# A change to a kernel

A Trainium2 kernel in Tile for eight cores. Each change is traced through the code before it is run; then its result is given, and at the end why.

## The inputs

From the reference program:

~~~python
kernel_name = 'mk_prb_d2_jaxref_r8_cb4391'
~~~

The reference program's inputs, by name, type and shape, before any split over the cores:

~~~text
L0_attn_x: bfloat16 [2, 1024, 128]
L0_attn_ln_w: bfloat16 [128]
L0_attn_ln_b: bfloat16 [128]
L0_attn_qkv_w: bfloat16 [384, 128]
L0_attn_qkv_b: bfloat16 [384]
L0_attn_out_w: bfloat16 [128, 128]
L0_attn_out_b: bfloat16 [128]
L0_ffn_gate_w: bfloat16 [128, 64]
L0_ffn_gate_b: bfloat16 [64]
L0_ffn_w1: bfloat16 [64, 128, 512]
L0_ffn_b1: bfloat16 [64, 512]
L0_ffn_w2: bfloat16 [64, 512, 128]
L0_ffn_b2: bfloat16 [64, 128]
L1_attn_W_rvk: bfloat16 [384, 128]
L1_attn_W_out: bfloat16 [128, 128]
L1_attn_time_decay: bfloat16 [128]
L1_attn_time_first: bfloat16 [128]
L1_ffn_Wg: bfloat16 [128, 8]
L1_ffn_W1: bfloat16 [8, 128, 256]
L1_ffn_b1: bfloat16 [8, 256]
L1_ffn_W2: bfloat16 [8, 256, 128]
L1_ffn_b2: bfloat16 [8, 128]
~~~

## The kernel

This version passes the check below. Parts that the changes do not touch are left out, as marked.

~~~python
import numpy as np
import ml_dtypes
import concourse.bass as bass
from concourse import mybir
F32 = mybir.dt.float32
BF = mybir.dt.bfloat16
I32 = mybir.dt.int32
AF = mybir.ActivationFunctionType
OP = mybir.AluOpType
AX = mybir.AxisListType
GROUPS = [list(range(8))]
LN2 = 0.6931471805599453
def input_shard_spec():
    e8 = ("core_a", "core_b", "hbm")
    return {
        "L0_ffn_w1": (e8, None, None),
        "L0_ffn_b1": (e8, None),
        "L0_ffn_w2": (e8, None, None),
        "L0_ffn_b2": (e8, None),
    }
def _consts():
    r = np.arange(128)
    ident = np.eye(128)
# ... lines 24 to 30 stand in the diff
        for s0 in range(16):
            for s1 in range(16):
                if (s0 // 2) ^ (4 * b) < (s1 // 2) ^ (4 * b):
# ... lines 34 to 47 stand in the diff
        cf[:, 12 + v] = (r // 8) % 4 == v
    cf[:, 16:] = np.arange(256)[None, :]
    c8 = np.zeros((8, 512 + 1024), np.float32)
    for e in range(8):
        c8[e, 0:512] = np.arange(512) % 8 == e
        c8[e, 512:] = np.arange(1024) // 128 == e
    c8 = c8.astype(ml_dtypes.bfloat16)
    ct = np.zeros((8, 16), np.float32)
    for me in range(8):
        for q in range(8):
            if q // 4 == me // 4 and q < me:
# ... lines 59 to 73 stand in the diff
    d_io = nc.inline_tensor(io_np, "k_io")
    d_wt = nc.inline_tensor(wt_np, "k_wt")
    with tc.sbuf_pool(name="sb", bufs=1) as sb, \
            tc.sbuf_pool(name="wk", bufs=2) as wk, \
            tc.sbuf_pool(name="ep", bufs=3) as ep, \
            tc.psum_pool(name="pS", bufs=2) as pS, \
            tc.psum_pool(name="pO", bufs=1) as pO, \
            tc.psum_pool(name="pM", bufs=3) as pM:
        def st(shape, dt, name):
            return sb.tile(shape, dt, name=name)
        def ps1(shape=(128, 512), dt=F32):
            return pM.tile(list(shape), dt, name="m", tag="m")
        def ps2():
            return pS.tile([128, 1024], F32, name="S", tag="S")
        pid = nc.sync.partition_id()
        bat = pid // 4
        xs = st([128, 18, 128], BF, "xs")
        cb = st([128, 512], BF, "cb")
        S.dma_start(out=cb[:], in_=d_cb[:, :])
        qw = st([128, 3, 128], BF, "qw")
        S.dma_start(out=qw[:], in_=ins["L0_attn_qkv_w"].rearrange("(a p) d -> p a d", p=128))
        nc.sync.dma_start(out=xs[:, 0:8, :].rearrange("p (a j) d -> p a (j d)", j=2),
                          in_=xf[bass.ds(bat * 1024, 1024), :].rearrange("(a p j) d -> p a (j d)", p=128, j=2))
        nc.sync.dma_start(out=xs[:, 8:10, :], in_=xf[bass.ds(pid * 256, 256), :].rearrange("(h p) d -> p h d", p=128))
        nc.sync.dma_start(out=xs[:, 10:18, :].rearrange("p (a j) d -> p a (j d)", j=2),
                          in_=xf[bass.ds((1 - bat) * 1024, 1024), :].rearrange("(a p j) d -> p a (j d)", p=128, j=2))
        qbr = st([1, 384], BF, "qbr")
        S.dma_start(out=qbr[:], in_=ins["L0_attn_qkv_b"][:].unsqueeze(0))
        S.preload_act_table_set("natural_log_exp_and_others")
        lnw = st([128, 2], BF, "lnw")
        gw = st([128, 72], BF, "gw")
        qb = st([128, 1], BF, "qb")
        gbb = st([128, 72], BF, "gbb")
        cf = st([128, 272], F32, "cf")
        with nc.allow_non_contiguous_dma(reason="small parameter vectors"):
            G.dma_start(out=lnw[:, 0:1], in_=ins["L0_attn_ln_w"][:].unsqueeze(1))
            G.dma_start(out=lnw[:, 1:2], in_=ins["L0_attn_ln_b"][:].unsqueeze(1))
            G.dma_start(out=gw[:, 0:64], in_=ins["L0_ffn_gate_w"][:, :])
            G.dma_start(out=cf[:], in_=d_cf[:, :])
            nc.sync.dma_start(out=gw[:, 64:72], in_=ins["L0_ffn_gate_w"][:, bass.ds(pid * 8, 8)])
            nc.sync.dma_start(out=gbb[:, 64:72], in_=ins["L0_ffn_gate_b"][bass.ds(pid * 8, 8)].unsqueeze(0).to_broadcast([128, 8]))
            G.dma_start(out=gbb[:, 0:64], in_=ins["L0_ffn_gate_b"][:].unsqueeze(0).to_broadcast([128, 64]))
            G.dma_start(out=qb[:], in_=ins["L0_attn_qkv_b"][256:384].unsqueeze(1))
        wt = st([128, 128], BF, "wt")
# ... lines 118 to 126 stand in the diff
        nc.sync.dma_start(out=w1[:], in_=ins["L0_ffn_w1"].rearrange("e d h -> d e h"))
        w2 = st([128, 8, 4, 128], BF, "w2")
        nc.sync.dma_start(out=w2[:].rearrange("p e t d -> p e (t d)"),
                          in_=ins["L0_ffn_w2"].rearrange("e (p t) d -> p e (t d)", p=128))
        b1 = st([8, 512], BF, "b1")
        nc.sync.dma_start(out=b1[:], in_=ins["L0_ffn_b1"][:, :])
        b2 = st([8, 128], BF, "b2")
        nc.sync.dma_start(out=b2[:], in_=ins["L0_ffn_b2"][:, :])
        ow = st([128, 128], BF, "ow")
        nc.sync.dma_start(out=ow[:], in_=ins["L0_attn_out_w"][:, :])
        obb = st([128, 128], BF, "obb")
        nc.sync.dma_start(out=obb[:], in_=ins["L0_attn_out_b"][:].unsqueeze(0).to_broadcast([128, 128]))
        rw = st([128, 3, 128], BF, "rw")
        nc.sync.dma_start(out=rw[:], in_=ins["L1_attn_W_rvk"].rearrange("(a p) d -> p a d", p=128))
        row = st([128, 128], BF, "row")
        nc.sync.dma_start(out=row[:], in_=ins["L1_attn_W_out"][:, :])
        tdf = st([128, 2], BF, "tdf")
        with nc.allow_non_contiguous_dma(reason="small parameter vectors"):
            nc.sync.dma_start(out=tdf[:, 0:1], in_=ins["L1_attn_time_decay"][:].unsqueeze(1))
            nc.sync.dma_start(out=tdf[:, 1:2], in_=ins["L1_attn_time_first"][:].unsqueeze(1))
        wg = st([128, 8], BF, "wg")
        nc.sync.dma_start(out=wg[:], in_=ins["L1_ffn_Wg"][:, :])
# ... lines 149 to 152 left out
                          in_=ins["L1_ffn_W2"].rearrange("e (p t) d -> p e (t d)", p=128))
        mb1 = st([8, 256], BF, "mb1")
        nc.sync.dma_start(out=mb1[:], in_=ins["L1_ffn_b1"][:, :])
        mb2 = st([1, 1024], BF, "mb2")
        nc.sync.dma_start(out=mb2[:], in_=ins["L1_ffn_b2"].rearrange("e d -> (e d)").unsqueeze(0))
        ct = st([128, 16], F32, "ct")
        nc.sync.dma_start(out=ct[:], in_=d_ct[bass.ds(pid, 1), :].to_broadcast([128, 16]))
        ident = cb[:, 0:128]
        blk8 = cb[:, 128:256]
        us = cb[:, 256:384]
        ones = cb[:, 384:512]
        ind_e = c8[:, 0:512]
        sel8 = c8[:, 512:1536]
        epsc = st([128, 4], F32, "epsc")
# ... lines 167 to 172 stand in the diff
                V.bn_stats(s6[:, i, :], x_ap[:, i, :])
            mean = st([128, n], F32, name + "m")
            dm = st([128, n], F32, name + "d")
            v = st([128, n], F32, name + "v")
            V.tensor_tensor(dm[:], s6[:, :, 1], s6[:, :, 4], op=OP.subtract)
            V.tensor_tensor(mean[:], s6[:, :, 1], s6[:, :, 4], op=OP.add)
            V.tensor_tensor(v[:], s6[:, :, 2], s6[:, :, 5], op=OP.add)
            V.scalar_tensor_tensor(dm[:], dm[:], 32.0, dm[:], op0=OP.mult, op1=OP.mult)
            V.tensor_tensor(v[:], v[:], dm[:], op=OP.add)
            V.tensor_scalar(mean[:], mean[:], 0.5, None, op0=OP.mult)
            return mean, v
        def rstd(v, n, name, scale=1.0 / 128, eps=0):
            t = st([128, n], F32, name + "l")
            r = st([128, n], F32, name + "r")
# ... lines 187 to 215 stand in the diff
            T.matmul(u, lhsT=qbr[0:1, w * 128:(w + 1) * 128], rhs=ones[0:1, 0:1].to_broadcast([1, n]), start=True, stop=False)
            T.matmul(u, lhsT=wqT[:, w, :], rhs=src, start=False, stop=True)
            sq = st([128, n], BF, name + "sq")
            S.activation(sq[:], u, AF.Square)
            T.matmul(ss, lhsT=blk8, rhs=sq[:], start=True, stop=True)
            lg = st([128, n], F32, name + "lg")
            S.activation(lg[:], ss, AF.Ln, scale=65536.0)
            rn = st([128, n], F32, name + "rn")
            S.activation(rn[:], lg[:], AF.Exp, scale=-0.5, bias=epsc[:, 2:3])
            V.scalar_tensor_tensor(dst, rn[:], 1e12, u, op0=OP.min, op1=OP.mult)
        qT = st([128, 256], BF, "qT")
        qk_norm(qT[:], 0, hT[:, 1024:1280], 256, "q")
        kT = st([128, 1024], BF, "kT")
        qm = st([128, 2, 4, 128], BF, "qm")
        for v in range(4):
            V.tensor_scalar(qm[:, :, v, :], qT[:].rearrange("p (h t) -> p h t", h=2), cf[:, 12 + v:13 + v], None, op0=OP.mult)
        v9 = st([128, 8, 16, 9], BF, "v9")
# ... lines 233 to 288 stand in the diff
        V.scalar_tensor_tensor(gc[:], pg[:, 0:72], -1.0 / 128, gw[:], op0=OP.mult, op1=OP.add)
        gch = st([128, 72], BF, "gch")
        V.tensor_copy(gch[:], gc[:])
# ... lines 292 to 299 stand in the diff
                T.matmul(pl[:, i * 72:(i + 1) * 72], lhsT=xT[:, i0 + i, :], rhs=gch[:], start=True, stop=False)
# ... lines 301 to 441 stand in the diff
        G.memset(Pf[:, 0:1], -1.0e38)
        G.memset(Af[:, 0:1], 0.0)
        G.memset(Bf[:, 0:1], 0.0)
        M0 = st([128, 256], F32, "M0")
        N0 = st([128, 256], F32, "N0")
        D0 = st([128, 256], F32, "D0")
        SG = st([128, 256], F32, "SG")
        MR = st([128, 256], F32, "MR")
        x1m = st([128, 2, 128], F32, "x1m")
        def layer1(half):
            lo, hi = half * 128, half * 128 + 128
            O3 = obuf[half].rearrange("p (h d) -> p h d", d=9)
            rd = wk.tile([128, 16], F32, name="rd")
            V.reciprocal(rd[:], O3[:, :, 8])
            on = wk.tile([128, 128], BF, name="on")
            V.tensor_tensor(on[:].rearrange("p (h d) -> p h d", d=8), O3[:, :, 0:8], rd[:].unsqueeze(2).to_broadcast([128, 16, 8]), op=OP.mult)
            pt = ps1([128, 1024], BF)
            T.transpose(pt[:, 0:128], on[:], ident)
            onT = wk.tile([128, 128], BF, name="onT")
            V.tensor_copy(onT[:], pt[:, 0:128])
            px = ps1()
            for r in range(8):
                T.matmul(px[:, 0:128], lhsT=ident, rhs=rcv[:, r, lo:hi], start=(r == 0), stop=False)
            T.matmul(px[:, 0:128], lhsT=onT[:], rhs=owT, start=False, stop=True)
            x1 = wk.tile([128, 128], F32, name="x1")
            V.tensor_tensor(x1[:], px[:, 0:128], base[:, half, :], op=OP.add)
# ... lines 468 to 472 left out
            S.activation(lv[:], mv[:, 1:2], AF.Ln, bias=epsc[:, 0:1])
            rs = wk.tile([128, 1], F32, name="rs")
            S.activation(rs[:], lv[:], AF.Exp, scale=-0.5)
            xn1 = wk.tile([128, 128], F32, name="xn1")
            V.tensor_scalar(xn1[:], x1[:], mv[:, 0:1], rs[:, 0:1], op0=OP.subtract, op1=OP.mult)
            pt2 = ps1()
            T.transpose(pt2[:, 0:128], xn1[:], identf[:])
# ... lines 480 to 482 left out
            S.copy(xnTf[:], pt2[:, 0:128])
            pr = ps1()
            for a in range(3):
                T.matmul(pr[:, a * 128:(a + 1) * 128], lhsT=wT[:, 1 + a, :], rhs=xnT[:], start=True, stop=True)
            T.matmul(pr[:, 384:392], lhsT=xnTf[:], rhs=wgf[:], start=True, stop=True)
# ... lines 488 to 490 left out
            V.tensor_tensor_scan(Pf[:, lo + 1:hi + 1], wB[:], k_, Pf[:, lo:lo + 1], op0=OP.add, op1=OP.max)
            ea = wk.tile([128, 4, 128], F32, name="ea")
            V.scalar_tensor_tensor(ea[:, 0, :], Pf[:, lo:hi], wd[:, 0:1], Pf[:, lo + 1:hi + 1], op0=OP.add, op1=OP.subtract)
            V.tensor_tensor(ea[:, 1, :], k_, Pf[:, lo + 1:hi + 1], op=OP.subtract)
            V.scalar_tensor_tensor(M0[:, lo:hi], k_, uf[:, 0:1], Pf[:, lo:hi], op0=OP.add, op1=OP.max)
            V.tensor_tensor(ea[:, 2, :], Pf[:, lo:hi], M0[:, lo:hi], op=OP.subtract)
            V.scalar_tensor_tensor(ea[:, 3, :], k_, uf[:, 0:1], M0[:, lo:hi], op0=OP.add, op1=OP.subtract)
            ee = wk.tile([128, 4, 128], F32, name="ee")
            S.activation(ee[:], ea[:], AF.Exp)
            ev = wk.tile([128, 2, 128], F32, name="ev")
            V.tensor_tensor(ev[:], ee[:, 1::2, :], v_.unsqueeze(1).to_broadcast([128, 2, 128]), op=OP.mult)
            V.tensor_tensor_scan(Af[:, lo + 1:hi + 1], ee[:, 0, :], ev[:, 0, :], Af[:, lo:lo + 1], op0=OP.mult, op1=OP.add)
            V.tensor_tensor_scan(Bf[:, lo + 1:hi + 1], ee[:, 0, :], ee[:, 1, :], Bf[:, lo:lo + 1], op0=OP.mult, op1=OP.add)
            V.tensor_tensor(N0[:, lo:hi], ee[:, 2, :], Af[:, lo:hi], op=OP.mult)
            V.tensor_tensor(N0[:, lo:hi], N0[:, lo:hi], ev[:, 1, :], op=OP.add)
            V.tensor_tensor(D0[:, lo:hi], ee[:, 2, :], Bf[:, lo:hi], op=OP.mult)
            V.tensor_tensor(D0[:, lo:hi], D0[:, lo:hi], ee[:, 3, :], op=OP.add)
            sa = wk.tile([128, 128], F32, name="sa")
            S.activation(sa[:], r_, AF.Abs)
            S.activation(SG[:, lo:hi], sa[:], AF.Exp, scale=-1.0)
            G.tensor_scalar(SG[:, lo:hi], SG[:, lo:hi], 1.0, 1.0, op0=OP.mult, op1=OP.add)
            G.tensor_scalar(MR[:, lo:hi], r_, 0.0, None, op0=OP.min)
# ... lines 513 to 516 left out
            V.tensor_scalar(gl[:], lg, g8[:, 0:1], None, op0=OP.subtract)
            ge = wk.tile([128, 8], F32, name="ge")
            gs = wk.tile([128, 1], F32, name="gs")
            S.activation(ge[:], gl[:], AF.Exp, accum_out=gs[:])
            gr = wk.tile([128, 1], F32, name="gr")
            V.reciprocal(gr[:], gs[:])
            gk = wk.tile([128, 8], F32, name="gk")
            V.tensor_scalar(gk[:], lg, g8[:, 1:2], gr[:, 0:1], op0=OP.is_ge, op1=OP.mult)
            gg = wk.tile([128, 8], F32, name="gg")
            V.tensor_tensor(gg[:], gk[:], ge[:], op=OP.mult)
            hm = wk.tile([128, 2, 8, 128], BF, name="hm")
            for t in range(2):
                for q in range(2):
                    pz = ps1()
                    T.matmul(pz[:], lhsT=mb1[:, t::2], rhs=sel8[:, q * 512:(q + 1) * 512], start=True, stop=False, skip_group_check=True)
# ... lines 532 to 538 stand in the diff
            acc = x1
            for q in range(2):
                pm = ps1()
                T.matmul(pm[:], lhsT=ones[0:1, :], rhs=mb2[0:1, q * 512:(q + 1) * 512], start=True, stop=False, skip_group_check=True)
                for e in range(4):
                    for t in range(2):
                        T.matmul(pm[:, e * 128:(e + 1) * 128], lhsT=hm[:, t, 4 * q + e, :], rhs=m2[:, 4 * q + e, t, :],
                                 start=False, stop=(e == 3 and t == 1), skip_group_check=True)
                for e in range(4):
                    nxt = x1m[:, half, :] if (q == 1 and e == 3) else wk.tile([128, 128], F32, name="acc%d" % (4 * q + e))[:]
# ... lines 549 to 557 stand in the diff
        V.tensor_copy(cs[:, 1:2], Af[:, 256:257])
        V.tensor_copy(cs[:, 2:3], Bf[:, 256:257])
        ca = st([128, 8, 3], F32, "ca")
        with tc.collective(replica_groups=GROUPS, shared_outs=[ca[:]], sems=1) as cc:
            (sem,) = cc.sems
            n = cc.remote_dma_broadcast_einops(ca[:], cs[:], remote_sem=sem, repeat="R p f -> S p R f")
            cc.wait_inc(sem, n, acquire=[ca[:]])
        nw = st([128, 8], F32, "nw")
        V.scalar_tensor_tensor(nw[:], ct[:, 0:8], wd[:, 0:1], ct[:, 8:16], op0=OP.mult, op1=OP.add)
        cl = st([128, 8], F32, "cl")
        V.tensor_tensor(cl[:], ca[:, :, 0], nw[:], op=OP.add)
        cp = st([128, 1], F32, "cp")
        V.tensor_reduce(cp[:], cl[:], axis=AX.X, op=OP.max)
        V.tensor_scalar(cl[:], cl[:], cp[:, 0:1], None, op0=OP.subtract)
        S.activation(cl[:], cl[:], AF.Exp)
        cw = st([128, 2, 8], F32, "cw")
        V.tensor_tensor(cw[:], ca[:, :, 1:3].rearrange("p r f -> p f r"), cl[:].unsqueeze(1).to_broadcast([128, 2, 8]), op=OP.mult)
        cab = st([128, 2], F32, "cab")
        V.tensor_reduce(cab[:], cw[:], axis=AX.X, op=OP.add)
        mm = st([128, 256], F32, "mm")
        V.scalar_tensor_tensor(mm[:], tw[:], cp[:, 0:1], M0[:], op0=OP.add, op1=OP.max)
        fa = st([128, 2, 256], F32, "fa")
        V.tensor_tensor(fa[:, 0, :], M0[:], mm[:], op=OP.subtract)
        V.scalar_tensor_tensor(fa[:, 1, :], tw[:], cp[:, 0:1], mm[:], op0=OP.add, op1=OP.subtract)
        fe = st([128, 2, 256], F32, "fe")
        S.activation(fe[:], fa[:], AF.Exp)
        V.tensor_tensor(D0[:], D0[:], fe[:, 0, :], op=OP.mult)
        V.scalar_tensor_tensor(D0[:], fe[:, 1, :], cab[:, 1:2], D0[:], op0=OP.mult, op1=OP.add)
        V.tensor_tensor(D0[:], D0[:], SG[:], op=OP.mult)
        S.activation(D0[:], D0[:], AF.Ln)
        V.tensor_tensor(N0[:], N0[:], fe[:, 0, :], op=OP.mult)
        V.scalar_tensor_tensor(N0[:], fe[:, 1, :], cab[:, 0:1], N0[:], op0=OP.mult, op1=OP.add)
        V.tensor_tensor(D0[:], MR[:], D0[:], op=OP.subtract)
        S.activation(D0[:], D0[:], AF.Exp)
        yw = st([128, 256], BF, "yw")
        V.tensor_tensor(yw[:], N0[:], D0[:], op=OP.mult)
        x2 = st([128, 256], BF, "x2")
        pf = ps1()
        for h in range(2):
            T.matmul(pf[:, h * 128:(h + 1) * 128], lhsT=yw[:, h * 128:(h + 1) * 128], rhs=roT, start=True, stop=True)
        V.tensor_tensor(x2[:], pf[:, 0:256], x1m[:].rearrange("p h d -> p (h d)"), op=OP.add)
        ev_ = st([128, 8, 256], BF, "every")
        with tc.collective(replica_groups=GROUPS, shared_outs=[ev_[:]], sems=1) as cc:
            (sem,) = cc.sems
# ... lines 602 to 606 stand in the diff
~~~

## The check

Each version is built for the chip and then run in the instruction-level simulator with its race detector on. The run must end, and the outputs must be finite and agree with the reference within bounds. A version can fail by a data race, a semaphore race, a deadlock, NaN or inf, wrong values, a read of memory that it has not written, or a refusal by the build. The simulator fills memory that was never written with NaN and refuses most reads of bytes that still belong to an earlier tile. Tile gives a tile its slot at its first write; tiles of one tag take their slots in the order in which the code first writes them, while other ready work may be reordered; a deadlock over slots is found when the kernel is built.

## Change 1, to the kernel above

~~~diff
--- before.py
+++ after.py
@@ -24,7 +24,7 @@
     us = (r[:, None] < r[None, :]).astype(np.float32)
     ones = np.ones((128, 128))
     blk8 = (r[:, None] // 8 == r[None, :] // 8).astype(np.float32)
-    iota_c = np.ascontiguousarray(np.broadcast_to((np.arange(512) // 8)[None, :], (128, 512))).astype(ml_dtypes.bfloat16)
+    iota_c = np.ascontiguousarray(np.broadcast_to((np.arange(512) // 8 - 128)[None, :], (128, 512))).astype(ml_dtypes.bfloat16)
     cb = np.concatenate([ident, blk8, us, ones], axis=1).astype(ml_dtypes.bfloat16)
     wt = np.zeros((2, 16, 8, 16, 8), np.float32)
     for b in range(2):
@@ -34,14 +34,9 @@
                     for e in range(8):
                         wt[b, s0, e, s1, e] = 1
     wt = wt.reshape(256, 128).astype(ml_dtypes.bfloat16)
-    sel = np.zeros((128, 16, 16, 8), np.float32)
-    for i in range(16):
-        for e in range(8):
-            sel[i * 8 + e, i, :, e] = 1
-    sel = sel.reshape(128, 2048).astype(ml_dtypes.bfloat16)
     cf = np.zeros((128, 16 + 256), np.float32)
     for s in range(4):
-        cf[:, s] = 16 * s + r // 8
+        cf[:, s] = 16 * s + r // 8 - 128
     for e in range(8):
         cf[:, 4 + e] = r % 8 == e
     for v in range(4):
@@ -59,15 +54,15 @@
                 ct[me, q] = (me - 1 - q) * 256
             else:
                 ct[me, 8 + q] = -1.0e30
-    return cb, sel, cf, c8, ct, iota_c, wt
+    return cb, cf, c8, ct, iota_c, wt
 def kernel(tc, ins, outs):
     nc = tc.nc
     out = outs[0].rearrange("b n d -> (b n) d")
     xf = ins["L0_attn_x"].rearrange("b n d -> (b n) d")
     V, S, G, T = nc.vector, nc.scalar, nc.gpsimd, nc.tensor
-    cb_np, sel_np, cf_np, c8_np, ct_np, io_np, wt_np = _consts()
+    cb_np, cf_np, c8_np, ct_np, io_np, wt_np = _consts()
     d_cb = nc.inline_tensor(cb_np, "k_cb")
-    d_sel = nc.inline_tensor(sel_np, "k_sel")
+    scr = nc.dram_tensor("k_scr", [64, 256], BF)
     d_cf = nc.inline_tensor(cf_np, "k_cf")
     d_c8 = nc.inline_tensor(c8_np, "k_c8")
     d_ct = nc.inline_tensor(ct_np, "k_ct")
@@ -118,9 +113,6 @@
         nc.sync.dma_start(out=wt[:], in_=d_wt[bass.ds(bat * 128, 128), :])
         iota_c = st([128, 512], BF, "iota_c")
         nc.sync.dma_start(out=iota_c[:], in_=d_io[:, :])
-        sel = st([128, 16, 128], BF, "sel")
-        nc.sync.dma_start(out=sel[:, 0:8, :], in_=d_sel[:, bass.ds(bat * 1024, 1024)].rearrange("p (i s) -> p i s", i=8))
-        nc.sync.dma_start(out=sel[:, 8:16, :], in_=d_sel[:, bass.ds((1 - bat) * 1024, 1024)].rearrange("p (i s) -> p i s", i=8))
         c8 = st([8, 1536], BF, "c8")
         nc.sync.dma_start(out=c8[:], in_=d_c8[:, :])
         w1 = st([128, 8, 512], BF, "w1")
@@ -167,6 +159,13 @@
         G.memset(epsc[:, 0:1], 1e-5)
         G.memset(epsc[:, 1:2], 1e-10)
         G.memset(epsc[:, 2:3], 8 * LN2)
+        OB = pO.tile([128, 512], F32, name="OB", tag="O")
+        zw = st([128, 128], BF, "zw")
+        V.memset(zw[:], 0.0)
+        def keep(n=1, first=False):
+            for _ in range(n):
+                T.matmul(OB[:, 288:512], lhsT=zw[:], rhs=zw[:, 0:1].to_broadcast([128, 224]), start=first, stop=True, skip_group_check=True)
+                first = False
         def stats(x_ap, n, name):
             s6 = st([128, n, 6], F32, name + "6")
             for i in range(n):
@@ -187,29 +186,40 @@
             S.activation(t[:], v[:], AF.Ln, bias=epsc[:, eps:eps + 1], scale=scale)
             S.activation(r[:], t[:], AF.Exp, scale=-0.5)
             return r
+        keep(20, True)
         pw = ps1([128, 1024], BF)
         for a in range(3):
             T.transpose(pw[:, a * 128:(a + 1) * 128], qw[:, a, :], ident)
         wqT = st([128, 3, 128], BF, "wqT")
         S.copy(wqT[:].rearrange("p a b -> p (a b)"), pw[:, 0:384])
         lnwf = st([128, 2], F32, "lnwf")
-        V.tensor_copy(lnwf[:], lnw[:])
+        G.tensor_scalar(lnwf[:], lnw[:], 1.0, 0.0, op0=OP.mult, op1=OP.add)
+        slot = list(range(8)) + list(range(10, 18))
+        xT = st([128, 16, 128], BF, "xT")
+        def x_t(k):
+            pt = ps1([128, 1024], BF)
+            for i in range(8):
+                T.transpose(pt[:, i * 128:(i + 1) * 128], xs[:, slot[8 * k + i], :], ident)
+            S.copy(xT[:, 8 * k:8 * k + 8, :].rearrange("p a b -> p (a b)"), pt[:])
         am, av = stats(xs[:, 0:10, :], 10, "a")
         ar = rstd(av, 10, "a2", scale=(1 + 1e-5) / 128, eps=1)
         nma = st([128, 10], F32, "nma")
         V.scalar_tensor_tensor(nma[:], am[:], -1.0, ar[:], op0=OP.mult, op1=OP.mult)
         xn2 = st([128, 10, 128], BF, "xn2")
-        for i in range(10):
-            if i in (4, 5, 6, 7):
+        for i in (8, 0, 1, 2, 3, 9, 4, 5, 6, 7):
+            if i in (9, 4, 5, 6):
                 S.activation(xn2[:, i, :], xs[:, i, :], AF.Identity, bias=nma[:, i:i + 1], scale=ar[:, i:i + 1])
             else:
                 V.tensor_scalar(xn2[:, i, :], xs[:, i, :], am[:, i:i + 1], ar[:, i:i + 1], op0=OP.subtract, op1=OP.mult)
         hT = st([128, 1280], BF, "hT")
-        for lo, n in ((0, 4), (8, 2), (4, 4)):
+        for lo, n in ((8, 2), (0, 4), (4, 4)):
             pt = ps1([128, 1024], BF)
             for i in range(n):
                 T.transpose(pt[:, i * 128:(i + 1) * 128], xn2[:, lo + i, :], ident)
-            V.tensor_scalar(hT[:, lo * 128:(lo + n) * 128], pt[:, 0:n * 128], lnwf[:, 0:1], lnwf[:, 1:2], op0=OP.mult, op1=OP.add)
+            if lo == 0:
+                S.activation(hT[:, 0:512], pt[:, 0:512], AF.Identity, bias=lnwf[:, 1:2], scale=lnwf[:, 0:1])
+            else:
+                V.tensor_scalar(hT[:, lo * 128:(lo + n) * 128], pt[:, 0:n * 128], lnwf[:, 0:1], lnwf[:, 1:2], op0=OP.mult, op1=OP.add)
         def qk_norm(dst, w, src, n, name):
             t = ps2()
             u, ss = t[:, 0:n], t[:, 512:512 + n]
@@ -233,56 +243,24 @@
         G.memset(v9[:, :, :, 8:9], 1.0)
         for k in range(2):
             qk_norm(kT[:, 512 * k:512 * k + 512], 1, hT[:, 512 * k:512 * k + 512], 512, "k%d" % k)
+        for k in range(2):
             pv = ps1()
             for i in range(4):
                 T.matmul(pv[:, i * 128:(i + 1) * 128], lhsT=hT[:, (4 * k + i) * 128:(4 * k + i + 1) * 128], rhs=wqT[:, 2, :], start=True, stop=True)
             V.tensor_copy(v9[:, 4 * k:4 * k + 4, :, 0:8], pv[:].rearrange("p (i h d) -> p i h d", i=4, d=8))
-        obuf = {}
-        OB = pO.tile([128, 512], F32, name="OB", tag="O")
-        zw = st([128, 128], BF, "zw")
-        G.memset(zw[:], 0.0)
-        def keep(o):
-            T.matmul(o, lhsT=zw[:], rhs=ones[:, 0:1].to_broadcast([128, o.shape[-1]]), start=False, stop=True, skip_group_check=True)
-        def attention(half, j0, j1, warm=0):
-            with tc.high_priority(offset=6000):
-                attention_(half, j0, j1, warm)
-        def attention_(half, j0, j1, warm):
-            if j0 == 0:
-                obuf[half] = OB[:, 144 * half:144 * half + 144]
-            O = obuf[half]
-            for j in range(j0, j1):
-                for gp in range(2):
-                    s_ = ps2()
-                    for gi in range(2):
-                        g = 2 * gp + gi
-                        T.matmul(s_[:, gi * 512:(gi + 1) * 512], lhsT=kT[32 * g:32 * g + 32, j * 128:(j + 1) * 128],
-                                 rhs=qm[32 * g:32 * g + 32, half, :, :].rearrange("p v t -> p (v t)"), start=True, stop=True)
-                    e_ = ep.tile([128, 2, 4, 128], BF, name="E", tag="E")
-                    S.activation(e_[:].rearrange("p g v t -> p (g v t)"), s_[:], AF.Exp, scale=float(8 ** 0.5))
-                    for gi in range(2):
-                        for v in range(4):
-                            h = (2 * gp + gi) * 4 + v
-                            T.matmul(O[:, h * 9:(h + 1) * 9], lhsT=e_[:, gi, v, :], rhs=v9[:, j, h, :],
-                                     start=(j == 0 and h == 0), stop=(j == 7), skip_group_check=True)
+        x_t(0)
+        x_t(1)
         sr = st([128, 16], F32, "sr")
         sm2, sv2 = stats(xs[:, 10:18, :], 8, "s")
         r1 = rstd(av, 10, "a1")
         r1b = rstd(sv2, 8, "s1")
-        V.tensor_copy(sr[:, 0:8], r1[:, 0:8])
-        V.tensor_copy(sr[:, 8:16], r1b[:])
+        nmr = st([128, 16], F32, "nmr")
+        G.tensor_copy(sr[:, 0:8], r1[:, 0:8])
+        G.tensor_copy(sr[:, 8:16], r1b[:])
+        G.tensor_tensor(nmr[:, 0:8], am[:, 0:8], r1[:, 0:8], op=OP.mult)
+        G.tensor_tensor(nmr[:, 8:16], sm2[:], r1b[:], op=OP.mult)
+        G.tensor_scalar(nmr[:], nmr[:], -1.0, 0.0, op0=OP.mult, op1=OP.add)
         xn = st([128, 16, 128], BF, "xn")
-        nmr = st([128, 16], F32, "nmr")
-        V.scalar_tensor_tensor(nmr[:, 0:8], am[:, 0:8], -1.0, r1[:, 0:8], op0=OP.mult, op1=OP.mult)
-        V.scalar_tensor_tensor(nmr[:, 8:16], sm2[:], -1.0, r1b[:], op0=OP.mult, op1=OP.mult)
-        slot = list(range(8)) + list(range(10, 18))
-        for i in range(16):
-            G.tensor_scalar(xn[:, i, :], xs[:, slot[i], :], sr[:, i:i + 1], nmr[:, i:i + 1], op0=OP.mult, op1=OP.add)
-        xT = st([128, 16, 128], BF, "xT")
-        for k in range(2):
-            pt = ps1([128, 1024], BF)
-            for i in range(8):
-                T.transpose(pt[:, i * 128:(i + 1) * 128], xs[:, slot[8 * k + i], :], ident)
-            S.copy(xT[:, 8 * k:8 * k + 8, :].rearrange("p a b -> p (a b)"), pt[:])
         pg = ps1()
         T.matmul(pg[:, 0:72], lhsT=ones, rhs=gw[:], start=True, stop=True)
         gc = st([128, 72], F32, "gc")
@@ -292,8 +270,9 @@
         gcl = st([128, 72], BF, "gcl")
         V.tensor_tensor(gcl[:], gc[:], gch[:], op=OP.subtract)
         gbf = st([128, 72], F32, "gbf")
-        V.tensor_copy(gbf[:], gbb[:])
+        G.tensor_copy(gbf[:], gbb[:])
         lgt = st([128, 16, 72], F32, "lgt")
+        t8 = st([128, 16, 8], F32, "t8")
         for (i0, n) in ((0, 6), (6, 6), (12, 4)):
             pl = ps1()
             for i in range(n):
@@ -301,141 +280,173 @@
                 T.matmul(pl[:, i * 72:(i + 1) * 72], lhsT=xT[:, i0 + i, :], rhs=gcl[:], start=False, stop=True)
             V.tensor_tensor(lgt[:, i0:i0 + n, :], pl[:, 0:n * 72].rearrange("p (i e) -> p i e", e=72),
                             sr[:, i0:i0 + n].unsqueeze(2).to_broadcast([128, n, 72]), op=OP.mult)
-        V.tensor_tensor(lgt[:], lgt[:], gbf[:].unsqueeze(1).to_broadcast([128, 16, 72]), op=OP.add)
-        t8 = st([128, 16, 8], F32, "t8")
+            G.tensor_tensor(lgt[:, i0:i0 + n, :], lgt[:, i0:i0 + n, :], gbf[:].unsqueeze(1).to_broadcast([128, n, 72]), op=OP.add)
         for i in range(16):
             V.max(t8[:, i, :], lgt[:, i, 0:64])
         mk = st([128, 16, 8], BF, "mk")
         V.tensor_tensor(mk[:], lgt[:, :, 64:72], t8[:, :, 2:3].to_broadcast([128, 16, 8]), op=OP.is_ge)
+        for i in range(16):
+            G.tensor_scalar(xn[:, i, :], xs[:, slot[i], :], sr[:, i:i + 1], nmr[:, i:i + 1], op0=OP.mult, op1=OP.add)
         eg = st([128, 16, 11], F32, "eg")
-        V.tensor_tensor(eg[:, :, 0:8], lgt[:, :, 64:72], t8[:, :, 0:1].to_broadcast([128, 16, 8]), op=OP.subtract)
-        V.tensor_tensor(eg[:, :, 8:11], t8[:, :, 0:3], t8[:, :, 0:1].to_broadcast([128, 16, 3]), op=OP.subtract)
-        with tc.high_priority(offset=20000):
-            S.activation(eg[:], eg[:], AF.Exp)
-        gd = st([128, 16], F32, "gd")
-        V.tensor_reduce(gd[:], eg[:, :, 8:11], axis=AX.X, op=OP.add)
-        gdr = st([128, 16], F32, "gdr")
-        V.reciprocal(gdr[:], gd[:])
-        gt = st([128, 16, 8], BF, "gt")
-        V.tensor_tensor(eg[:, :, 0:8], eg[:, :, 0:8], gdr[:].unsqueeze(2).to_broadcast([128, 16, 8]), op=OP.mult)
-        V.tensor_tensor(gt[:], eg[:, :, 0:8], mk[:], op=OP.mult)
-        mkp = mk[:].rearrange("p (k j) e -> p k j e", j=2)
-        pt_ = ps1()
-        T.matmul(pt_[:, 0:128], lhsT=mk[:].rearrange("p i e -> p (i e)"), rhs=ones, start=True, stop=True)
-        totB = st([128, 128], BF, "totB")
-        V.tensor_copy(totB[:], pt_[:, 0:128])
-        pp = ps1()
-        pp4 = pp[:, 0:128].rearrange("p (k j e) -> p k j e", j=2, e=8)
-        for j in range(2):
-            T.matmul(pp4, lhsT=us, rhs=mkp[:, :, j:j + 1, :].to_broadcast([128, 8, 2, 8]), start=(j == 0), stop=False, skip_group_check=True)
-        T.matmul(pp4[:, :, 1, :], lhsT=ident, rhs=mkp[:, :, 0, :], start=False, stop=False, skip_group_check=True)
-        T.matmul(pp[:, 0:128], lhsT=totB[:], rhs=wt[:], start=False, stop=True, skip_group_check=True)
-        pen = st([128, 128], F32, "pen")
-        V.tensor_scalar(pen[:], mk[:].rearrange("p i e -> p (i e)"), -1000.0, 1000.0, op0=OP.mult, op1=OP.add)
-        posm = st([128, 16, 8], BF, "posm")
-        V.tensor_tensor(posm[:].rearrange("p i e -> p (i e)"), pp[:, 0:128], pen[:], op=OP.add)
-        P = st([128, 16, 64, 8], BF, "P")
-        for i in range(0, 16, 4):
-            V.tensor_tensor(P[:, i:i + 4, :, :], posm[:, i:i + 4, :].unsqueeze(2).to_broadcast([128, 4, 64, 8]),
-                            iota_c[:].rearrange("p (c e) -> p c e", e=8).unsqueeze(1).to_broadcast([128, 4, 64, 8]), op=OP.is_equal)
-        pb = ps1()
-        for i in range(16):
-            T.matmul(pb[:], lhsT=xn[:, i, :], rhs=P[:, i, :, :].rearrange("p c e -> p (c e)"), start=(i == 0), stop=(i == 15))
-        bufT = st([128, 64, 8], BF, "bufT")
-        V.tensor_copy(bufT[:].rearrange("p c e -> p (c e)"), pb[:])
-        pgs = ps1()
-        for s in range(4):
-            for i in range(16):
-                T.matmul(pgs[:, s * 8:(s + 1) * 8], lhsT=P[:, i, s * 16:(s + 1) * 16, :].rearrange("p c e -> p (c e)"),
-                         rhs=gt[:, i, :], start=(i == 0), stop=(i == 15))
-        gsm = st([128, 4, 8], F32, "gsm")
-        V.tensor_tensor(gsm[:], pgs[:, 0:32].rearrange("p (s e) -> p s e", e=8), cf[:, 4:12].unsqueeze(1).to_broadcast([128, 4, 8]), op=OP.mult)
-        gsl = st([128, 4], F32, "gsl")
-        V.tensor_reduce(gsl[:], gsm[:], axis=AX.X, op=OP.add)
-        ppt = ps1([128, 1024], BF)
-        T.transpose(ppt[:, 0:128], posm[:].rearrange("p i e -> p (i e)"), ident)
-        posT = st([128, 128], BF, "posT")
-        V.tensor_copy(posT[:], ppt[:, 0:128])
-        posB = st([128, 2048], BF, "posB")
-        for k in range(4):
-            pq = ps1()
-            for i in range(4):
-                T.matmul(pq[:, i * 128:(i + 1) * 128], lhsT=sel[:, 4 * k + i, :], rhs=posT[:], start=True, stop=True)
-            V.tensor_copy(posB[:, k * 512:(k + 1) * 512].rearrange("q (r p j) -> q r j p", r=2, j=2),
-                          pq[:].rearrange("q (r j p) -> q r j p", r=2, j=2))
-        PT = st([128, 4, 2048], BF, "PT")
-        for s in range(4):
-            V.tensor_scalar(PT[:, s, :], posB[:], cf[:, s:s + 1], None, op0=OP.is_equal)
-        attention(0, 0, 8)
-        attention(1, 0, 3)
-        hTs = st([128, 4, 64, 8], BF, "hTs")
-        for k in range(2):
-            ph = ps2()
-            for t in range(2):
-                ht = 2 * k + t
-                T.matmul(ph[:, t * 512:(t + 1) * 512], lhsT=b1[:, ht::4], rhs=ind_e, start=True, stop=False, skip_group_check=True)
-                for e in range(8):
-                    T.matmul(ph[:, t * 512 + e:(t + 1) * 512:8], lhsT=w1[:, e, ht::4], rhs=bufT[:, :, e],
-                             start=False, stop=(e == 7), skip_group_check=True)
-            with tc.high_priority(offset=20000):
-              S.activation(hTs[:, 2 * k:2 * k + 2, :, :].rearrange("p t c e -> p (t c e)"), ph[:], AF.Gelu)
-        py = ps1()
-        T.matmul(py[:], lhsT=b2[:], rhs=ind_e, start=True, stop=False, skip_group_check=True)
-        for e in range(8):
-            for ht in range(4):
-                T.matmul(py[:, e::8], lhsT=w2[:, e, ht, :], rhs=hTs[:, ht, :, e], start=False, stop=(e == 7 and ht == 3), skip_group_check=True)
-        yT = st([128, 512], BF, "yT")
-        V.tensor_copy(yT[:], py[:])
-        pyt = ps1([128, 1024], BF)
-        for s in range(4):
-            T.transpose(pyt[:, s * 128:(s + 1) * 128], yT[:, s * 128:(s + 1) * 128], ident)
-        y = st([128, 4, 128], BF, "y")
-        for s in range(4):
-            V.tensor_scalar(y[:, s, :], pyt[:, s * 128:(s + 1) * 128], gsl[:, s:s + 1], None, op0=OP.mult)
-        snd = st([128, 8, 256], BF, "snd")
-        for k in range(4):
-            pc = ps1()
-            for i in range(4):
-                ti = 4 * k + i
-                for s in range(4):
-                    T.matmul(pc[:, i * 128:(i + 1) * 128], lhsT=PT[:, s, ti * 128:(ti + 1) * 128],
-                             rhs=y[:, s, :], start=(s == 0), stop=(s == 3))
-            V.tensor_copy(snd[:, 2 * k:2 * k + 2, :].rearrange("p c f -> p (c f)"), pc[:])
-        rcv = st([128, 8, 256], BF, "rcv")
-        with tc.collective(replica_groups=GROUPS, shared_outs=[rcv[:]], sems=1) as cc:
-            (sem,) = cc.sems
-            n = cc.remote_dma_broadcast_einops(rcv[:], snd[:], remote_sem=sem, rearrange="R p S f -> S p R f")
-            cc.wait_inc(sem, n, acquire=[rcv[:]])
+        G.tensor_tensor(eg[:, :, 0:8], lgt[:, :, 64:72], t8[:, :, 0:1].to_broadcast([128, 16, 8]), op=OP.subtract)
+        G.tensor_tensor(eg[:, :, 8:11], t8[:, :, 0:3], t8[:, :, 0:1].to_broadcast([128, 16, 3]), op=OP.subtract)
         pw2 = ps1([128, 1024], BF)
         T.transpose(pw2[:, 0:128], ow[:], ident)
         for a in range(3):
             T.transpose(pw2[:, (1 + a) * 128:(2 + a) * 128], rw[:, a, :], ident)
         T.transpose(pw2[:, 512:640], row[:], ident)
         wT = st([128, 5, 128], BF, "wT")
-        V.tensor_copy(wT[:].rearrange("p a b -> p (a b)"), pw2[:, 0:640])
         owT, roT = wT[:, 0, :], wT[:, 4, :]
-        po = ps1()
-        T.matmul(po[:, 0:128], lhsT=qb[:, 0:1].to_broadcast([128, 128]), rhs=owT, start=True, stop=True)
         obF = st([128, 128], F32, "obF")
-        V.tensor_tensor(obF[:], po[:, 0:128], obb[:], op=OP.add)
         base = st([128, 2, 128], F32, "base")
-        for h in range(2):
-            V.tensor_scalar(base[:, h, :], xs[:, 8 + h, :], am[:, 8 + h:9 + h], r1[:, 8 + h:9 + h], op0=OP.subtract, op1=OP.mult)
-        V.tensor_tensor(base[:], base[:], xs[:, 8:10, :], op=OP.add)
-        V.tensor_tensor(base[:], base[:], obF[:].unsqueeze(1).to_broadcast([128, 2, 128]), op=OP.add)
-        identf = st([128, 128], F32, "identf")
-        G.tensor_scalar(identf[:], ident, 1.0, 0.0, op0=OP.mult, op1=OP.add)
-        wgf = st([128, 8], F32, "wgf")
-        G.tensor_scalar(wgf[:], wg[:], 1.0, 0.0, op0=OP.mult, op1=OP.add)
         wd = st([128, 1], F32, "wd")
         S.activation(wd[:], tdf[:, 0:1], AF.Exp)
-        V.tensor_scalar(wd[:], wd[:], -1.0, None, op0=OP.mult)
+        G.tensor_scalar(wd[:], wd[:], -1.0, 0.0, op0=OP.mult, op1=OP.add)
+        identf = st([128, 128], F32, "identf")
+        G.tensor_copy(identf[:], ident)
+        wgf = st([128, 8], F32, "wgf")
+        G.tensor_copy(wgf[:], wg[:])
         uf = st([128, 1], F32, "uf")
-        V.tensor_copy(uf[:], tdf[:, 1:2])
+        G.tensor_copy(uf[:], tdf[:, 1:2])
         tw = st([128, 256], F32, "tw")
-        V.tensor_scalar(tw[:], cf[:, 16:272], wd[:, 0:1], None, op0=OP.mult)
         wB = st([128, 128], F32, "wB")
-        V.tensor_scalar(wB[:], cf[:, 16:144], 0.0, wd[:, 0:1], op0=OP.mult, op1=OP.add)
+        def consts2():
+            V.tensor_copy(wT[:].rearrange("p a b -> p (a b)"), pw2[:, 0:640])
+            po = ps1()
+            T.matmul(po[:, 0:128], lhsT=qb[:, 0:1].to_broadcast([128, 128]), rhs=owT, start=True, stop=True)
+            V.tensor_tensor(obF[:], po[:, 0:128], obb[:], op=OP.add)
+            for h in range(2):
+                V.tensor_scalar(base[:, h, :], xs[:, 8 + h, :], am[:, 8 + h:9 + h], r1[:, 8 + h:9 + h], op0=OP.subtract, op1=OP.mult)
+            V.tensor_tensor(base[:], base[:], xs[:, 8:10, :], op=OP.add)
+            V.tensor_tensor(base[:], base[:], obF[:].unsqueeze(1).to_broadcast([128, 2, 128]), op=OP.add)
+            V.tensor_scalar(tw[:], cf[:, 16:272], wd[:, 0:1], None, op0=OP.mult)
+            V.tensor_scalar(wB[:], cf[:, 16:144], 0.0, wd[:, 0:1], op0=OP.mult, op1=OP.add)
+        rcv = st([128, 8, 256], BF, "rcv")
+        def moe():
+            yield 3
+            mkp = mk[:].rearrange("p (k j) e -> p k j e", j=2)
+            pt_ = ps1()
+            T.matmul(pt_[:, 0:128], lhsT=mk[:].rearrange("p i e -> p (i e)"), rhs=ones, start=True, stop=True)
+            totB = st([128, 128], BF, "totB")
+            V.tensor_copy(totB[:], pt_[:, 0:128])
+            pp = ps1()
+            pp4 = pp[:, 0:128].rearrange("p (k j e) -> p k j e", j=2, e=8)
+            for j in range(2):
+                T.matmul(pp4, lhsT=us, rhs=mkp[:, :, j:j + 1, :].to_broadcast([128, 8, 2, 8]), start=(j == 0), stop=False, skip_group_check=True)
+            T.matmul(pp4[:, :, 1, :], lhsT=ident, rhs=mkp[:, :, 0, :], start=False, stop=False, skip_group_check=True)
+            yield 0
+            T.matmul(pp[:, 0:128], lhsT=totB[:], rhs=wt[:], start=False, stop=True, skip_group_check=True)
+            posm = st([128, 2, 8, 8], BF, "posm")
+            for j in range(2):
+                V.scalar_tensor_tensor(posm[:, j, :, :], mkp[:, :, j, :], -128.0, pp4[:, :, j, :], op0=OP.mult, op1=OP.add)
+            P = st([128, 2, 8, 64, 8], BF, "P")
+            it3 = iota_c[:].rearrange("p (c e) -> p c e", e=8)
+            def pbuild(eng, j, k0, n):
+                eng.tensor_tensor(P[:, j, k0:k0 + n, :, :], posm[:, j, k0:k0 + n, :].unsqueeze(2).to_broadcast([128, n, 64, 8]),
+                                  it3.unsqueeze(1).to_broadcast([128, n, 64, 8]), op=OP.is_equal)
+            pbuild(V, 0, 0, 2)
+            pbuild(V, 1, 0, 2)
+            ppt = ps1([128, 1024], BF)
+            for j in range(2):
+                T.transpose(ppt[0:64, j * 128:(j + 1) * 128], posm[:, j, :, :].rearrange("p k e -> p (k e)"), ident)
+            posT = st([64, 128, 2], BF, "posT")
+            V.tensor_copy(posT[:].rearrange("q p j -> q j p"), ppt[0:64, 0:256].rearrange("q (j p) -> q j p", j=2))
+            nc.sync.dma_start(out=scr[:, :], in_=posT[:].rearrange("q p j -> q (p j)"))
+            PB = st([128, 8, 256], BF, "PB")
+            sv = scr[:, :].rearrange("(k e) t -> e k t", e=8)
+            for hb in range(2):
+                src0 = bat * 4 if hb == 0 else (1 - bat) * 4
+                nc.sync.dma_start(out=PB[:, 4 * hb:4 * hb + 4, :].rearrange("(c e) k t -> c e k t", e=8),
+                                  in_=sv[:, bass.ds(src0, 4), :].unsqueeze(0).to_broadcast([16, 8, 4, 256]))
+            pbuild(G, 0, 7, 1)
+            pbuild(G, 1, 7, 1)
+            for k0, n in ((2, 2), (4, 3)):
+                for j in range(2):
+                    pbuild(V, j, k0, n)
+            yield 0
+            pb = ps1()
+            order = [(k, j) for k in range(8) for j in range(2)]
+            for i, (k, j) in enumerate(order):
+                T.matmul(pb[:], lhsT=xn[:, 2 * k + j, :], rhs=P[:, j, k, :, :].rearrange("p c e -> p (c e)"), start=(i == 0), stop=(i == 15))
+                if i % 2 == 1:
+                    yield 0
+            bufT = st([128, 64, 8], BF, "bufT")
+            V.tensor_copy(bufT[:].rearrange("p c e -> p (c e)"), pb[:])
+            S.activation(eg[:], eg[:], AF.Exp)
+            gd = st([128, 16], F32, "gd")
+            V.tensor_reduce(gd[:], eg[:, :, 8:11], axis=AX.X, op=OP.add)
+            gdr = st([128, 16], F32, "gdr")
+            V.reciprocal(gdr[:], gd[:])
+            gt = st([128, 16, 8], BF, "gt")
+            G.tensor_tensor(eg[:, :, 0:8], eg[:, :, 0:8], gdr[:].unsqueeze(2).to_broadcast([128, 16, 8]), op=OP.mult)
+            G.tensor_tensor(gt[:], eg[:, :, 0:8], mk[:], op=OP.mult)
+            keep(1)
+            yield 0
+            hTs = st([128, 4, 64, 8], BF, "hTs")
+            phs = []
+            def ffn1(ht):
+                ph = ps1()
+                T.matmul(ph[:], lhsT=b1[:, ht::4], rhs=ind_e, start=True, stop=False, skip_group_check=True)
+                for e in range(8):
+                    T.matmul(ph[:, e::8], lhsT=w1[:, e, ht::4], rhs=bufT[:, :, e], start=False, stop=(e == 7), skip_group_check=True)
+                phs.append(ph)
+            def gelu(ht):
+                S.activation(hTs[:, ht, :, :].rearrange("p c e -> p (c e)"), phs[ht][:], AF.Gelu)
+            for ht in range(3):
+                ffn1(ht)
+                yield 0
+            for ht in range(4):
+                gelu(ht)
+                if ht == 0:
+                    ffn1(3)
+            PT = st([128, 4, 2048], BF, "PT")
+            for s in range(4):
+                V.tensor_scalar(PT[:, s, :], PB[:].rearrange("p k t -> p (k t)"), cf[:, s:s + 1], None, op0=OP.is_equal)
+            pgs = ps1()
+            for s in range(4):
+                for i, (k, j) in enumerate(order):
+                    T.matmul(pgs[:, s * 8:(s + 1) * 8], lhsT=P[:, j, k, s * 16:(s + 1) * 16, :].rearrange("p c e -> p (c e)"),
+                             rhs=gt[:, 2 * k + j, :], start=(i == 0), stop=(i == 15))
+                if s == 1:
+                    yield 0
+            gsm = st([128, 4, 8], F32, "gsm")
+            V.tensor_tensor(gsm[:], pgs[:, 0:32].rearrange("p (s e) -> p s e", e=8), cf[:, 4:12].unsqueeze(1).to_broadcast([128, 4, 8]), op=OP.mult)
+            gsl = st([128, 4], F32, "gsl")
+            V.tensor_reduce(gsl[:], gsm[:], axis=AX.X, op=OP.add)
+            yield 0
+            py = ps1()
+            T.matmul(py[:], lhsT=b2[:], rhs=ind_e, start=True, stop=False, skip_group_check=True)
+            for e in range(8):
+                for ht in range(4):
+                    T.matmul(py[:, e::8], lhsT=w2[:, e, ht, :], rhs=hTs[:, ht, :, e], start=False, stop=(e == 7 and ht == 3), skip_group_check=True)
+                if e in (1, 3, 5):
+                    yield 0
+            yT = st([128, 512], BF, "yT")
+            V.tensor_copy(yT[:], py[:])
+            yield 0
+            pyt = ps1([128, 1024], BF)
+            for s in range(4):
+                T.transpose(pyt[:, s * 128:(s + 1) * 128], yT[:, s * 128:(s + 1) * 128], ident)
+            y = st([128, 4, 128], BF, "y")
+            for s in range(4):
+                V.tensor_scalar(y[:, s, :], pyt[:, s * 128:(s + 1) * 128], gsl[:, s:s + 1], None, op0=OP.mult)
+            yield 0
+            snd = st([128, 8, 256], BF, "snd")
+            for k in range(4):
+                pc = ps1()
+                for i in range(4):
+                    ti = 4 * k + i
+                    for s in range(4):
+                        T.matmul(pc[:, i * 128:(i + 1) * 128], lhsT=PT[:, s, ti * 128:(ti + 1) * 128],
+                                 rhs=y[:, s, :], start=(s == 0), stop=(s == 3))
+                    if i % 2 == 1:
+                        yield 0
+                V.tensor_copy(snd[:, 2 * k:2 * k + 2, :].rearrange("p c f -> p (c f)"), pc[:])
+            with tc.collective(replica_groups=GROUPS, shared_outs=[rcv[:]], sems=1) as cc:
+                (sem,) = cc.sems
+                n = cc.remote_dma_broadcast_einops(rcv[:], snd[:], remote_sem=sem, rearrange="R p S f -> S p R f")
+                cc.wait_inc(sem, n, acquire=[rcv[:]])
+            consts2()
         Pf = st([128, 257], F32, "Pf")
         Af = st([128, 257], F32, "Af")
         Bf = st([128, 257], F32, "Bf")
@@ -532,7 +543,7 @@
                     for e in range(4):
                         T.matmul(pz[:, e * 128:(e + 1) * 128], lhsT=m1[:, 4 * q + e, t::2], rhs=xnT[:], start=False, stop=(e == 3), skip_group_check=True)
                     dst = hm[:, t, 4 * q:4 * q + 4, :].rearrange("p e t -> p (e t)")
-                    if half == 1 and q == 1:
+                    if q == 1:
                         S.activation(dst, pz[:], AF.Relu)
                     else:
                         V.tensor_scalar(dst, pz[:], 0.0, None, op0=OP.max)
@@ -549,9 +560,51 @@
                     V.scalar_tensor_tensor(nxt, pm[:, e * 128:(e + 1) * 128], gg[:, 4 * q + e:4 * q + e + 1], acc if isinstance(acc, type(nxt)) else acc[:],
                                            op0=OP.mult, op1=OP.add)
                     acc = nxt
-        with tc.high_priority(offset=20000):
-            layer1(0)
-        attention(1, 3, 8, 2)
+        units = [(half, j, gp) for half in range(2) for j in range(8) for gp in range(2)]
+        stile, etile = {}, {}
+        def a_s(u):
+            half, j, gp = units[u]
+            s_ = ps2()
+            for gi in range(2):
+                g = 2 * gp + gi
+                T.matmul(s_[:, gi * 512:(gi + 1) * 512], lhsT=kT[32 * g:32 * g + 32, j * 128:(j + 1) * 128],
+                         rhs=qm[32 * g:32 * g + 32, half, :, :].rearrange("p v t -> p (v t)"), start=True, stop=True)
+            stile[u] = s_
+        def a_exp(u):
+            e_ = ep.tile([128, 2, 4, 128], BF, name="E", tag="E")
+            S.activation(e_[:].rearrange("p g v t -> p (g v t)"), stile[u][:], AF.Exp, scale=float(8 ** 0.5))
+            etile[u] = e_
+        def a_pv(u):
+            half, j, gp = units[u]
+            for gi in range(2):
+                for v in range(4):
+                    h = (2 * gp + gi) * 4 + v
+                    o = 144 * half + h * 9
+                    T.matmul(OB[:, o:o + 9], lhsT=etile[u][:, gi, v, :], rhs=v9[:, j, h, :],
+                             start=(j == 0 and h == 0), stop=(j == 7), skip_group_check=True)
+        obuf = {h: OB[:, 144 * h:144 * h + 144] for h in range(2)}
+        steps = moe()
+        with tc.manual_schedule(engines={mybir.EngineType.PE, mybir.EngineType.Activation}):
+            hold, live = 0, True
+            a_s(0)
+            for u in range(32):
+                a_exp(u)
+                if u < 31:
+                    a_s(u + 1)
+                if u > 0:
+                    a_pv(u - 1)
+                if live and hold == 0:
+                    try:
+                        hold = next(steps)
+                    except StopIteration:
+                        live = False
+                else:
+                    keep(3)
+                    hold = max(0, hold - 1)
+            a_pv(31)
+        for _ in steps:
+            pass
+        layer1(0)
         layer1(1)
         cs = st([128, 3], F32, "cs")
         V.tensor_copy(cs[:, 0:1], Pf[:, 256:257])
@@ -602,5 +655,3 @@
             n = cc.remote_dma_broadcast_einops(ev_[:], x2[:], remote_sem=sem, repeat="R p f -> S p R f")
             cc.wait_inc(sem, n, acquire=[ev_[:]])
         nc.sync.dma_start(out=out.rearrange("(r h p) d -> p r h d", h=2, p=128), in_=ev_[:].rearrange("p r (h d) -> p r h d", h=2))
-        for _ in range(250):
-            keep(OB[:, 288:512])
~~~

### Trace

1. The hunks, in diff order.
 - `_consts`: `iota_c` and `cf[:, s]` shift by -128; `sel` is removed.
 - New DRAM `scr` [64,256] BF.
 - `OB`, `zw` and `keep` move up; `keep` writes `OB[:, 288:512]`.
 - Layer-norm work is reordered; `x_t` uses tag m; several small copies move to G.
 - Router: bias add, `eg`, `gt` and `nmr` move to G.
 - `pw2` (tag m) is written before the expert part but read in `consts2`.
 - `moe()` becomes a generator: `posm` and `P` become (j, k, ...), `posT` goes through `scr` to `PB`, and `ph` becomes four one-bank tiles.
 - `layer1`: half 0, q=1 Relu moves to ACT.
 - Attention becomes 32 units under `manual_schedule` for PE and Activation.
 - The 250 trailing `keep` calls go.

2. Encoding. `posm = -128*mk + pp`. A selected token at position 0 gives -128, and at position 63 gives -65; `iota_c` runs from -128 to -65. A selected token at position 64 gives -64, which matches nothing. An unselected token gives a count of at least 0, which matches nothing. Integers of magnitude at most 128 are exact in BF. `cf[:, s]` is 16s + r//8 - 128, the same code. Closed. The operands are `mkp` in SBUF and `pp4` in PSUM, so there is one PSUM input, as the Trainium skill allows for VectorE.

3. Layout of `P`. `pbuild` covers k=0..1 and k=2..3, 4..6 on V, and k=7 on G, each for both j. All 16 blocks are written. `lhsT=xn[:, 2 * k + j, :]` pairs with `P[:, j, k]`, and `gt[:, 2 * k + j, :]` uses the same index. G touches SBUF only, among others `P`, `posm`, `iota_c`, `lgt`, `gbf`, `eg`, `mk`, `sr`, `am`.

4. Is `PB` in the right token order? `ppt[0:64, j*128:...]` holds row k*8+e and column p; `posT` stores (p j), so t = 2p+j. The `xs` load gives token a*256 + 2p + j, with k = a. `scr` row k is local: 0..3 own batch, 4..7 the other. For bat=0 `src0` is 0 then 4; for bat=1 it is 4 then 0, so `PB` is in global order. Partition r = c*8+e reads row e, which agrees with `cf`'s r//8 and with `yT` columns c*8+e. The values close.

5. Is the `PB` DMA legal? The destination is `rearrange("(c e) k t -> c e k t", e=8)`, so dim 1 steps whole partitions. The Trainium skill warns that an SBUF-side DMA pattern whose non-leading dim steps partitions builds, yet mis-addresses on trn2 because the DGE takes partitions from dim 0. The source has c step 0 and e step 256, so the pair does not collapse together on that side. How the builder lowers the pair, and whether the simulator addresses it flat, is not shown. A real risk stays here; it would show as unwritten `PB` bytes.

6. Is `scr` ordered? The write `out=scr[:, :]` and the reads through `sv` are all on the sync queue. The Trainium skill says that a queue does not order a read after an earlier DMA's write; only the completion semaphore does. No explicit wait is printed. Dependency tracking must see the DRAM tensor; `scr` has a single name, one writer and two later readers, so an access history over tensors would order them. Whether a tensor made by `nc.dram_tensor` outside a pool is in that history is not shown. Second open risk.

7. PSUM space: `pS` 2 x 2 banks, `pO` 1, `pM` 3; the total is 8. SBUF: `sel`, `posB` (4 KiB each) and `pen` go, `PB` (4 KiB) arrives. No growth.

8. Slots of tag m. `pw2` may keep one slot until `V.tensor_copy(wT...)` in `consts2`, leaving two. `pt_` and `pp` take them; `ppt` takes `pt_`'s after `totB`; `pb` takes one after `posm` is written; `ffn1(0)` takes `ppt`'s; `ffn1(1)` takes `pb`'s after `bufT`. Does `ffn1(2)` lock up, needing `gelu(0)`?

9. Trips: u=0 returns 3; u=1,2,3 run `keep(3)`; u=4 takes the second step, and step n falls at u=n+2. `ffn1(0)` is at u=15, `ffn1(1)` at 16, `ffn1(2)` at 17, and the gelus at 18. PE at u=17 is `a_s(18)`, `a_pv(16)`, `ffn1(2)`. ACT is `a_exp(17)`, `a_exp(18)`, `gelu(0)`. `a_exp(18)` needs `a_s(18)`, earlier on PE, and the E slot of unit 15, freed by `a_pv(15)` at u=16. So `gelu(0)` does not need `ffn1(2)`; it frees `ph0` and PE goes on. `ffn1(3)` then waits for `gelu(1)`, which needs only `ffn1(1)`. `gelu(3)` follows `ffn1(3)`. No cycle, provided that the manual order is per engine, as `engines={...}` reads. The `wT` copy also stands on V, which is not in that set, so `pw2` may be freed earlier.

10. Tail. u=31 takes step 29; `for _ in steps` runs the rest: the last `pc` matmuls, the collective on `rcv`, and `consts2`. `wT`, `base` and `wB` are then written before `layer1(0)` reads them. No yield stands inside the `with tc.collective` block.

11. `OB` written-bits. `keep(20, True)` starts the bank on columns 288..511. Unit 0's `start=(j == 0 and h == 0)` clears the bank; heads 1..15 then overwrite at j=0 and add for j=1..7. Half 1 starts at `a_pv(16)`, issued at u=17, after `a_pv(15)` at u=16; half 0 is complete, and its data stays since only bits are cleared. Between them `keep` adds or writes zeros only in 288..511. MATMULs complete in program order by the Trainium skill. `zw` is memset on V before the first `keep`. Closed.

12. Four `ph` tiles: each starts its own bank with the bias matmul over 512 columns, and `ph[:, e::8]` then adds. `hTs` is filled for ht 0..3 before `py`. `pgs` restarts its bank at each s after the previous 8 columns are finished. `py` keeps its old structure.

13. Early part. `hT` for lo=0 uses `S.activation` with bias `lnwf[:, 1:2]` and scale `lnwf[:, 0:1]`: the same affine. `nmr` is -(mean * r), as before. `sr` is fully written before `lgt` uses it. `eg` is exponentiated after both G writes and before `gd` reads it. The Relu move computes the same maximum with 0.

14. Weighing. No certain fault follows from the printed lines. The riskiest new accesses are the `scr` round trip and the `(c e)` destination; the values close by step 4, while the ordering and the partition-stepping lowering rest on builder behaviour not shown. The slot question closes by step 9. A pass is forecast, with these two as the main doubt.

Verdict before the run: it passes the check (chance of passing: 58 in 100).

### Result

The version was refused by the build.

~~~text
AssertionError: tensor_tensor on nc.gpsimd: is_equal with in0 dt.bfloat16, in1 dt.bfloat16 and out dt.bfloat16 has no Pool-engine datapath: with a floating-point out the Pool engine runs only pow, or add, subtract and mult on floating-point inputs (neuron-cc: NCC_IBIR766 "the Pool engine only supports pow/add/subtract/mult for float TensorTensor", or NCC_IXCG966 / NCC_IXCG083 when in0 is a 32- or 64-bit integer); use nc.vector.tensor_tensor
~~~

## Trying a fix

The message names a Pool `tensor_tensor` whose op is `is_equal` and whose in0, in1 and out are all bfloat16. With a floating-point output the Pool engine's `tensor_tensor` runs only pow, or add, subtract and mult on floating-point inputs. In `pbuild`, `eng.tensor_tensor` compares `posm` with `it3` into `P`, all declared BF. The change set this off with `pbuild(G, 0, 7, 1)` and `pbuild(G, 1, 7, 1)`; the earlier code built every block on V. A repair can give these two blocks an engine that has the comparison in `tensor_tensor`, while block 7 of both j is still written for `pb` and `pgs`. Passing V does so and keeps the layout and encoding. The other printed `G.tensor_tensor` calls use only add, subtract or mult on floating-point inputs, so the slip stands nowhere else.

~~~diff
--- before.py
+++ after.py
@@ -359,6 +359,6 @@
                 nc.sync.dma_start(out=PB[:, 4 * hb:4 * hb + 4, :].rearrange("(c e) k t -> c e k t", e=8),
                                   in_=sv[:, bass.ds(src0, 4), :].unsqueeze(0).to_broadcast([16, 8, 4, 256]))
-            pbuild(G, 0, 7, 1)
-            pbuild(G, 1, 7, 1)
+            pbuild(V, 0, 7, 1)
+            pbuild(V, 1, 7, 1)
             for k0, n in ((2, 2), (4, 3)):
                 for j in range(2):
~~~

Both calls become the comparison that `pbuild(V, 0, 0, 2)` already makes, on one block instead of two, so the refused form is gone. All 16 blocks of `P` are still written; no tile, slot or space total changes, and V needs nothing from the later PE steps. The refusal may have hidden a second fault: the `PB` load steps partitions in its second dimension, and `scr` needs its reads ordered after its write. Those two keep the chance moderate. Chance of passing: 64 in 100.

The patched version was refused by the build.

~~~text
ValueError: Unable to balance aps with more than 3 dims for APs PB_601 and k_scr with shapes [16, 8, 4, 256] and [16, 8, 4, 256]; aps [[16384, 16], [2048, 8], [256, 4], [1, 256]] and [[0, 16], [256, 8], [2048, 4], [1, 256]]
Generated at kernel.py:359
ant_traceback:   File "test.py", line 543, in test_kernel
_ret = kernel(tc, ins, outs)
File "kernel.py", line 598, in kernel
hold = next(steps)
File "kernel.py", line 359, in moe
nc.sync.dma_start(out=PB[:, 4 * hb:4 * hb + 4, :].rearrange("(c e) k t -> c e k t", e=8),
I-602:  SP DMACopy wait:S[DMAHW3_88]>=64 wait:S[DMAHW4_88]>=48 out=[sym_ap(PB_601), R64[SP_bcreg0_lo:SP_bcreg0_hi]] in=[sym_ap(k_scr), R64[SP_bcreg0_lo:SP_bcreg0_hi]] queue=qSPDynamicHW mode=Copy oob_is_err=True cce_op=AluOpType.bypass single_packet=False ant_dge_precooked=False  update:S[DMAHW4_88]+=16 layer=timed_kernel
~~~

### A second try, on top of the first

The run shows that the first fault is gone and another one that it hid now shows, step 5's doubt in another form: a refusal, not unwritten bytes. The message says that the APs of `PB_601` and `k_scr`, both [16, 8, 4, 256], cannot be balanced with more than 3 dims. In the destination c steps 16384 and e 2048, while in the source c steps 0 and e 256, so c and e do not merge in the source. Nor do k and t merge in the source: `sv` steps 2048 per k for runs of 256. A repair needs at most three dims per transfer. Looping over c in Python leaves [8, 4, 256] on both sides and makes the destination a plain range of eight partitions, which also removes the partition step from a non-leading dim.

~~~diff
--- before.py
+++ after.py
@@ -357,6 +357,7 @@
             for hb in range(2):
                 src0 = bat * 4 if hb == 0 else (1 - bat) * 4
-                nc.sync.dma_start(out=PB[:, 4 * hb:4 * hb + 4, :].rearrange("(c e) k t -> c e k t", e=8),
-                                  in_=sv[:, bass.ds(src0, 4), :].unsqueeze(0).to_broadcast([16, 8, 4, 256]))
+                for c in range(16):
+                    nc.sync.dma_start(out=PB[8 * c:8 * c + 8, 4 * hb:4 * hb + 4, :],
+                                      in_=sv[:, bass.ds(src0, 4), :])
             pbuild(V, 0, 7, 1)
             pbuild(V, 1, 7, 1)
~~~

Each transfer has three dims, [8, 4, 256], on both sides. For c from 0 to 15 and both `hb`, the 32 transfers write every partition 8c+e and every k of `PB`, with the values that the broadcast meant. New risks are 32 transfers with a register-held offset and more completions for `PT` to wait for. The order of `scr` reads after its write and the manually ordered PE and Activation work remain untested, so the chance stays moderate. Chance of passing: 66 in 100.

The patched version passed the check.

The run confirms that the patched version, not run on a chip, builds and passes the check, including the ordering of the `scr` write and reads in the simulator. The patch cures both refusals. It gives up Pool's share of building `P` and makes 32 `PB` transfers in place of the change's two. A loop over k would also leave three dims, [16, 8, 256], but keep the partition step in dim 1. The second patch was not run without the first.

## Why change 1 failed

By the first message, Pool's `tensor_tensor` with a floating-point output has only pow, add, subtract and mult, and no compare; the kernel before the change was safe because that comparison ran as `V.tensor_tensor`. By the second, the builder must be able to balance the two sides of one DMA with at most three dims, and here the source's four dims do not merge. Before the change no such transfer existed: `posB` was built on chip from `sel` and `posT` by matmuls.

On a chip. The build refuses this version, so no program exists and nothing reaches a chip.

The trace in hindsight. Step 3 stopped short. It wrote "G touches SBUF only" and listed operands, which is true but tested Pool's memory access but not whether Pool has the operation at that dtype. The compare stood out as the only one of its kind among the Pool `tensor_tensor` calls. Step 14's forecast of a pass was wrong, and two refusals stood in its way.

Step 5 looked at the right line. It found that (c, e) does not merge on the source side, but did not go on to count the dims left on that side, and expected unwritten `PB` bytes. The build refused the transfer before any address could be tested.

Step 6's doubt did not come true in the simulator: the patched version keeps the `scr` round trip, with no explicit wait printed, and passes with the race detector on.

Step 9 stands on a recount: from the second step on, "step n falls at u=n+2" holds, and `ffn1(0)` runs in step 13. Step 2 ends at the first `yield 0`, step 3 ends before `pb`, steps 4 to 11 take the eight pairs, and step 12 ends after `keep(1)`. That gives u=15, and the patched version builds without a deadlock.

To carry over. When a change moves an elementwise instruction from the Vector engine to Pool, check the operation together with its input and output dtypes, since by the message Pool's float `tensor_tensor` has no compare. For each new DMA, also count the dims that remain on each side after merging: by the message, more than three are refused.
